# A change to a kernel

A Trainium2 kernel in raw Bass. Each change is traced through the code before it is run; then its result is given, and at the end why.

## The kernel

This version passes the check below. Parts that the changes do not touch are left out, as marked.

~~~python
from contextlib import ExitStack, nullcontext
import numpy as np
import concourse.bass as bass
from concourse import mybir
ALU = mybir.AluOpType
ACT = mybir.ActivationFunctionType
AX = mybir.AxisListType
F32 = mybir.dt.float32
F32R = mybir.dt.float32r
I32 = mybir.dt.int32
U32 = mybir.dt.uint32
P = 128
class Step:
# ... lines 14 to 20 left out
    def fixed(self):
        return self.m is None
    @property
    def number(self):
# ... lines 25 to 38 left out
    def upto(self, each, n=None):
        n = each if n is None else n
        if self.fixed:
            return self.off * each + n
        return self.m * (self.every * each) + (self.off * each + n)
def build(nc, x, decay, first, mix_k, mix_v, mix_r, wkT, wvT, wrT, woT, w1, b1, w2, b2, wgT, bg, out):
    B, T, C = x.shape
    E, _, F = w1.shape
    CC = C // P
    TC = 256
    NCH = T // TC
    TH = TC // P
    J = B * TH
    N = B * TC
    W = CC * N
    TOKENS = B * T
    BLK = 256
# ... lines 56 to 59 left out
    DUMMY = E * REGION
    REC = C + 1
    NOWHERE = 1 << 20
    FC = F // P
    PIECES = T // P
    RING = 4
# ... lines 66 to 71 stand in the diff
    x1d = nc.dram_tensor("x1_dram", (B, T, C), F32, kind="Internal").ap()
    with ExitStack() as ctx:
        def sb(name, shape, dt=F32, where=ctx):
            return where.enter_context(nc.sbuf_tensor(name, shape, dt))
        def sem(name):
            return ctx.enter_context(nc.semaphore(name))
        ident = sb("ident", [P, P])
        before = sb("before", [P, P])
# ... lines 80 to 82 left out
        decay_c = consts_c[:, 3 * CC:4 * CC]
        first_c = consts_c[:, 4 * CC:5 * CC]
# ... lines 85 to 89 left out
        dest_all = sb("dest_all", [P, NCH * J * 2], I32)
        half_neg = sb("half_neg", [P, J])
        eps_b = sb("eps_b", [P, J])
        top2 = sb("top2", [P, NCH, J, 2])
        score = sb("score", [P, NCH * J, 2])
        score_t = sb("score_t", [P, NCH * J, 2])
        pad_rec = sb("pad_rec", [P, REC])
# ... lines 97 to 100 left out
        ends_f = sb("ends_f", [1, E])
        starts_f = sb("starts_f", [1, E])
        rowbase = sb("rowbase", [1, E])
# ... lines 104 to 112 stand in the diff
        block_row = sb("block_row", [1, BLOCKS])
        row_f = sb("row_f", [1, BLOCKS])
        ex_f = sb("ex_f", [1, BLOCKS])
# ... lines 116 to 124 left out
        shift = sb("shift", [P, 2, J])
        neg_mean = sb("neg_mean", [P, J])
        stats = sb("stats", [P, J, 6])
# ... lines 128 to 133 stand in the diff
        xl = [sb(f"xl{n}", [P, CC, B, TC + 2], F32R, phase_a) for n in range(2)]
        wq = sb("wq", [P, 3, 2, 2, CC, C], F32R, phase_a)
        wo = sb("wo", [P, CC, C], F32, phase_a)
        wg = sb("wg", [P, CC, E], F32, phase_a)
        w_row = sb("w_row", [P, CC, TC], F32, phase_a)
# ... lines 139 to 159 stand in the diff
        x1T = sb("x1T", [P, CC, N], F32, phase_a)
        m8 = sb("m8", [P, J, 8], F32, phase_a)
# ... lines 162 to 173 left out
        xT_ps = ps("xT_ps", [P, CC, N], phase_a)
        k_ps = ps("k_ps", [P, CC, N], phase_a)
        vr_ps = [ps(f"vr_ps{n}", [P, N], phase_a) for n in range(2)]
# ... lines 177 to 182 left out
        wx = sb("wx", [P, 2, 2, WE], F32R)
# ... lines 184 to 206 left out
        carried = sem("carried")
        bias1_done, top2_done = sem("bias1_done"), sem("top2_done")
        consts_in, gate_in, raw_in = sem("consts_in"), sem("gate_in"), sem("raw_in")
        weights_in = [sem(f"weights_in{n}") for n in range(3)]
        consts_turned = sem("consts_turned")
        made, made2, padded = sem("made"), sem("made2"), sem("padded")
        setup_act, setup_dve = sem("setup_act"), sem("setup_dve")
        scaled = [sem(f"scaled{n}") for n in range(3)]
        w_hi, w_lo = sem("w_hi"), sem("w_lo")
        xin_in = [sem(f"xin_in{n}") for n in range(2)]
# ... lines 217 to 226 stand in the diff
        dest_done, cnt_done = sem("dest_done"), sem("cnt_done")
        x1T_done, x1T_out, lg_done = sem("x1T_done"), sem("x1T_out"), sem("lg_done")
        route, rank_done, slots = sem("route"), sem("rank_done"), sem("slots")
        rec_out = [sem(f"rec_out{n}") for n in range(2)]
# ... lines 231 to 236 stand in the diff
        tx_done, txh_done, txl_done = sem("tx_done"), sem("txh_done"), sem("txl_done")
        mm1_done, act_done = sem("mm1_done"), sem("act_done")
        aTh_done, aTl_done = sem("aTh_done"), sem("aTl_done")
        mm2_done, y_done = [sem(f"mm2_done{n}") for n in range(BH)], sem("y_done")
        exp_done, score_done = sem("exp_done"), sem("score_done")
        yy_in = [sem(f"yy_in{n}") for n in range(RING)]
        res_out = [sem(f"res_out{n}") for n in range(RING)]
        xx_in, y2_done, c_sum2 = sem("xx_in"), sem("y2_done"), sem("c_sum2")
        c_sum, c_bn, c_mv, c_var, c_rstd, c_res = (sem(n) for n in ("c_sum", "c_bn", "c_mv", "c_var", "c_rstd", "c_res"))
# ... lines 246 to 248 left out
        def chunks(eng, body):
            plain = lambda n: Step(None, n, 2, NCH)
            for n in range(-2, 2):
                body(plain(n))
            with eng.Fori(1, NCH // 2 - 1) as m:
                body(Step(m, 0, 2, NCH))
                body(Step(m, 1, 2, NCH))
            for n in range(NCH - 2, NCH + 2):
# ... lines 257 to 277 left out
        def column(i, b, k):
            at = (i.off // TH * J + b * TH + i.off % TH) * 2 + k
            return at if i.fixed else i.m * (i.every // TH * J * 2) + at
        def after(eng, semaphore, value):
            if not isinstance(value, int) or value > 0:
                eng.wait_ge(semaphore, value)
        def take_wait(eng):
            eng.sem_inc(carried, 1)
        def load_chunk(sp, to, ap, i, done):
            for b in range(B):
                sp.dma_start(to[:, b], ap[b, bass.ds(i.number * TC, TC), :].rearrange("(h p) c -> p h c", p=P)).then_inc(done, 16)
        def store_chunk(sp, ap, i, rows, done):
            for b in range(B):
                sp.dma_start(ap[b, bass.ds(i.number * TC, TC), :].rearrange("(h p) c -> p h c", p=P), rows[:, b]).then_inc(done, 16)
        def phase_b_may_start(eng):
            eng.wait_ge(table_done, 1)
            for n in range(2):
                eng.wait_ge(rec_out[n], NCH // 2 * REC_DMAS + BG)
                eng.wait_ge(x1_out[n], NCH // 2 * B * 16 + BG)
        def wscaled_of(n):
            return wscaled[n][:].rearrange("p c b t -> p (c b t)").rearrange("p (a c d) -> p a c d", a=2, c=CC)
        def scale_matrix(eng, n):
            eng.wait_ge(weights_in[n], 16)
            src = wraw[n][:].rearrange("p c b t -> p (c b t)")
            for a, factor in ((0, unmix_c), (1, mix_c)):
                for cc in range(CC):
                    eng.tensor_scalar(wscaled_of(n)[:, a, cc, :], src[:, cc * C:(cc + 1) * C], factor[:, n, cc:cc + 1], 0.0,
                                      ALU.mult, ALU.add).then_inc(scaled[n], 1)
        block = ctx.enter_context(nc.Block())
# ... lines 307 to 322 stand in the diff
            sp.dma_start(wo[:], woT.rearrange("(c p) d -> p c d", p=P)).then_inc(gate_in, 16)
            sp.dma_start(wg[:], wgT.rearrange("(c p) e -> p c e", p=P)).then_inc(gate_in, 16)
            def load_raw(e):
                sp.dma_start(raw[:, 0:W1E].rearrange("p (c f) -> p c f", c=CC),
                             w1[e].rearrange("(c p) f -> p c f", p=P)).then_inc(raw_in, 16)
                sp.dma_start(raw[:, W1E:WE].rearrange("p (c d) -> p c d", c=FC),
# ... lines 329 to 333 left out
            def step(i):
# ... lines 335 to 338 left out
                if (i - 2).exists:
                    sp.wait_ge(x1_done, (i - 2).upto(J))
# ... lines 341 to 343 left out
                if c.exists:
                    store_chunk(sp, x1d, c, rec[c.slot][:, :, 0, 0:C].rearrange("p (b h) c -> p b h c", b=B), x1_out[c.slot])
            chunks(sp, step)
            sp.wait_ge(table, 2)
            for e in range(E):
                row = sp.value_load(pad_row[0:1, e:e + 1], min_val=0, max_val=DUMMY - BLK)
                sp.dma_start(xs[bass.ds(row, BLK), :].rearrange("(h p) c -> p h c", p=P),
                             pad_rec[:].unsqueeze(1).broadcast_to([P, BH, REC])).then_inc(pads_out, 16)
            phase_b_may_start(sp)
            sp.wait_ge(weights_ready, 1)
            sp.wait_ge(rec_in[0], 16)
            load_raw(1)
            sp.dma_start(b2_b[:], b2.rearrange("(a e) c -> a (e c)", a=1).broadcast_to([P, E * C])).then_inc(bias_in, 16)
            for e in range(2, E):
                sp.wait_ge(weights_ready, e)
# ... lines 359 to 369 left out
            def load_outputs(i):
                sp.dma_start(yy[i.slot][:], ys_t[:, bass.ds(i.number * P, P), :].rearrange("b p c -> p b c")).then_inc(yy_in[i.slot], 16)
            def store_results(i):
                sp.wait_ge(c_res, i.upto(B))
                sp.dma_start(out[:, bass.ds(i.number * P, P), :].rearrange("b p c -> p b c"), res[i.slot][:]).then_inc(res_out[i.slot], 16)
# ... lines 375 to 392 left out
        def _(pool):
            pool.memset(ident[:], 0.0).then_inc(made, 1)
# ... lines 395 to 399 left out
            pool.affine_select(out=ident[:], in_=ident[:], compare_op=ALU.not_equal, fill=1.0, base=0,
# ... lines 401 to 407 left out
            for i in range(NCH):
                pool.iota(dest_all[:, i * 2 * J:(i + 1) * 2 * J], [[2 * T, B], [2 * P, TH], [1, 2]],
                          base=2 * TC * i, channel_multiplier=2).then_inc(made2, 1)
            pool.memset(xh[0][:, :, :, 0:1].bitcast(F32), 0.0).then_inc(xh_done, 1)
            pool.memset(xl[0][:, :, :, 0:1].bitcast(F32), 0.0).then_inc(xl_done, 1)
            pool.memset(pad_rec[:, 0:C], 0.0).then_inc(padded, 1)
# ... lines 414 to 422 stand in the diff
            scale_matrix(pool, 2)
            pool.iota(block_f[:], [[1, BLOCKS], [0, E]], base=0, channel_multiplier=0,
                      allow_small_or_imprecise_dtypes=True).then_inc(made, 1)
            pool.iota(block_row[:], [[BLK, BLOCKS]], base=-DUMMY, channel_multiplier=0,
                      allow_small_or_imprecise_dtypes=True).then_inc(made, 1)
            pool.wait_ge(padded, 2)
# ... lines 429 to 452 stand in the diff
                    pool.tensor_tensor(var_e[:], mv[:, :, 1], eps_b[:], ALU.add).then_inc(vare_done, 1)
                    pool.tensor_scalar(neg_mean[:], mv[:, :, 0], -1.0, 0.0, ALU.mult, ALU.add).then_inc(vare_done, 1)
# ... lines 455 to 457 left out
                    pool.tensor_tensor(shift[:, c.slot, :], neg_mean[:], rstd[:, c.slot, :], ALU.mult).then_inc(rstd_done, 1)
                c = i - 2
                if c.exists:
# ... lines 461 to 464 left out
                    for j in range(J):
                        for k in range(2):
                            n = 2 * j + k
                            pool.indirect_dma_start(
                                xs, bass.IndirectOffsetOnAxis(ap=slot_i[c.slot][:, n:n + 1], axis=0),
                                rec[c.slot][:, j, k, :], None, bounds_check=DUMMY - 1,
# ... lines 471 to 492 left out
            def norm_step(i):
# ... lines 494 to 497 left out
                pool.tensor_tensor(var_e[:, 0:B], mv_c[n][:, :, 1], eps_b[:, 0:B], ALU.add).then_inc(c_var, 1)
# ... lines 499 to 502 left out
                pool.tensor_tensor(shift_c[n][:], neg_mean[:, 0:B], rstd_c[n][:], ALU.mult).then_inc(c_rstd, 1)
            pieces(pool, norm_step)
        @block.tensor
        def _(pe):
            pe.wait_ge(made2, 7 + NCH)
            pe.wait_ge(consts_in, 5 * 16)
            pe.transpose(small_ps[:, 256:256 + 5 * CC], const_rows[:], ident[0:5 * CC, 0:5 * CC]).then_inc(consts_turned, 1)
            def turn_biases():
                pe.wait_ge(bias1_in, 16)
                pe.wait_ge(setup_dve, 1)
                pe.transpose(small_ps[:, 256:256 + E * FC], b1_rows[:], ident[0:E * FC, 0:E * FC]).then_inc(bias1_turned, 1)
            def transpose_x(c):
# ... lines 515 to 518 left out
                for cc in range(CC):
                    for j in range(J):
                        ins = pe.transpose(xT_ps[:, cc, j * P:(j + 1) * P],
                                           xin[c.slot][:, j // TH, j % TH, cc * P:(cc + 1) * P], ident[:])
                    ins.then_inc(xT_done, 1)
            def project(c, mat, oc, out_ps):
                terms = [(cc, now, a, b) for cc in range(CC) for now in range(2)
                         for a, b in ((0, xh), (0, xl), (1, xh))]
                for n, (cc, now, part, xpart) in enumerate(terms):
                    ins = pe.matmul(out_ps.rearrange("p (b t) -> p b t", b=B), wq[:, mat, now, part, cc, oc * P:(oc + 1) * P],
                                    xpart[c.slot][:, cc, :, now:now + TC],
                                    start=n == 0, stop=n == len(terms) - 1)
                return ins
            def out_project(c, b):
                for h in range(TH):
                    for cc in range(CC):
                        ins = pe.matmul(wo_ps[:, h, :], mixed[:, cc, b, h * P:(h + 1) * P], wo[:, cc, :],
                                        start=cc == 0, stop=cc == CC - 1)
                ins.then_inc(wo_done, 1)
            def score_rows(c):
                if c.exists:
                    pe.wait_ge(x1T_out, c.upto(CC))
                    pe.wait_ge(dest_done, c.upto(1))
                    pe.matmul(lg_ps, ones[0:1, :], bg_b[0:1, :].unsqueeze(1).broadcast_to([1, J, E]), start=True, stop=False)
                    for j in range(J):
                        for cc in range(CC):
                            ins = pe.matmul(lg_ps[:, j, :], x1T[:, cc, j * P:(j + 1) * P], wg[:, cc, :],
# ... lines 546 to 575 stand in the diff
                        if (i + 2).exists:
                            transpose_x(i + 2)
                    c = i - 1
                    if c.exists:
                        if n == 0:
                            if c.fixed and c.number == 0:
                                pe.wait_ge(gate_in, 48)
                            after(pe, res_done, (c - 1).upto(2))
                        else:
                            pe.wait_ge(res_done, c.upto(2, 1))
                        pe.wait_ge(mixed_done, c.upto(B, n + 1))
                        out_project(c, n)
                if i.fixed and i.number == -2:
                    turn_biases()
                if i.fixed and i.number >= NCH:
                    score_rows(i - 2)
                c = i - 2
                if c.exists:
                    pe.wait_ge(route, c.upto(ROUTE1))
                    pe.matmul(rank_ps, before[:], picks[:], start=True, stop=False)
                    for j in range(J - 1):
                        pe.matmul(rank_ps[:, j + 1:J, :], ones[:], picks[:, j:j + 1, :].broadcast_to([P, J - 1 - j, E]),
                                  start=False, stop=False)
                    pe.matmul(rank_ps, ones[:], seen[:].unsqueeze(1).broadcast_to([P, J, E]), start=False, stop=True).then_inc(rank_done, 1)
# ... lines 600 to 612 stand in the diff
                for b in range(FC // 2):
                    after(pe, act_done, (t - 1).upto(FC, 2 * b + 2))
                    for f in range(2):
                        terms = [(cc, part, a) for cc in range(CC) for part, a in ((0, xTh), (0, xTl), (1, xTh))]
                        for k, (cc, part, xpart) in enumerate(terms):
                            off = cc * F + (2 * b + f) * P
                            ins = pe.matmul(hT_ps[b][:, f, :], wx[:, s, part, off:off + P], xpart[t.slot % 2][:, cc, :],
                                            start=k == 0, stop=k == len(terms) - 1)
                    ins.then_inc(mm1_done, 1)
            def product2(t, s, h):
                terms = [(fc, a, b) for fc in range(FC) for a, b in ((aTh, 0), (aTh, 1), (aTl, 0))]
                for k, (fc, apart, part) in enumerate(terms):
                    off = W1E + fc * C
                    ins = pe.matmul(y_ps[h], apart[t.slot % 2][:, fc, h * P:(h + 1) * P], wx[:, s, part, off:off + C],
                                    start=k == 0, stop=k == len(terms) - 1)
                ins.then_inc(mm2_done[h], 1)
            used = blocks_in_use(pe)
            def block_step(t):
                u = t + 2
                if u.exists:
                    with if_used(pe, used, u):
                        pe.wait_ge(rec_in[u.slot], u.turn(16, 16))
                        after(pe, txl_done, (u - 1).upto(1))
                        for cc in range(CC):
                            for h in range(BH):
                                ins = pe.transpose(xT2_ps[:, cc, h * P:(h + 1) * P], recs[u.slot][:, h, cc * P:(cc + 1) * P], ident[:])
                        ins.then_inc(tx_done, 1)
                u = t + 1
                if u.exists:
                    with if_used(pe, used, u):
# ... lines 643 to 645 left out
                        pe.wait_ge(weights_ready, expert + 1)
# ... lines 647 to 650 left out
                if t.exists:
                    with if_used(pe, used, t):
# ... lines 653 to 659 left out
                        if t.fixed and t.number == 0:
# ... lines 661 to 664 left out
                        else:
                            full = pe.value_load(full_t[0:1, bass.ds(t.number, 1)], min_val=0, max_val=1)
# ... lines 667 to 675 left out
        def _(act):
            act.wait_ge(setup_dve, 1)
            act.activation(decay_c, decay_c, ACT.Exp).then_inc(setup_act, 1)
            def upper_weights(n):
                act.wait_ge(scaled[n], 2 * CC)
                act.activation(wq[:, n, :, 0, :, :], wscaled_of(n), ACT.Copy).then_inc(w_hi, 1)
            upper_weights(0)
# ... lines 683 to 718 stand in the diff
                    after(act, k_done, (c - 2).upto(CC))
                    if not c.fixed or c.number > 0:
# ... lines 721 to 723 left out
                    for cc in range(CC):
                        act.activation(xh[c.slot][:, cc, :, 1:TC + 1], xT_ps[:, cc, :].rearrange("p (b t) -> p b t", b=B),
                                       ACT.Copy).then_inc(xh_done, 1)
                c = i - 2
                if c.exists:
                    act.wait_ge(x1_done, c.upto(J))
# ... lines 730 to 736 stand in the diff
                                       ACT.Sigmoid).then_inc(gate_out, 1)
                if i.exists:
                    act.wait_ge(den_done, i.upto(1))
                    after(act, mixed_done, (i - 1).upto(B))
                    act.activation(r0[:], den[:], ACT.Ln).then_inc(ln_done, 1)
                    act.wait_ge(ln_done, i.upto(1))
                    act.activation(r0[:], r0[:], ACT.Exp, scale=-1.0).then_inc(r0_done, 1)
                c = i - 1
                if c.exists:
# ... lines 746 to 748 left out
                    for j in range(J):
                        act.activation(rec[c.slot][:, j, 0, 0:C], xres[c.slot][:, j // TH, j % TH, :], ACT.Identity,
                                       bias=shift[:, c.slot, j:j + 1], scale=rstd[:, c.slot, j:j + 1]).then_inc(x1_done, 1)
# ... lines 752 to 754 left out
                if i.fixed and i.number == -2:
# ... lines 756 to 760 left out
            def load_records(u):
                row = act.value_load(row_t[0:1, bass.ds(u.number, 1)], min_val=0, max_val=DUMMY)
                act.dma_start(recs[u.slot][:], xs[bass.ds(row, BLK), :].rearrange("(h p) c -> p h c", p=P)).then_inc(rec_in[u.slot], 16)
            load_records(Step(None, 0, RING, BLOCKS))
            act.wait_ge(score_done, 1)
            act.activation(score_t[:, :, 0:1], score_t[:, :, 0:1], ACT.Exp).then_inc(exp_done, 1)
            def activate(u, expert, func):
                for b in range(FC // 2 + 1):
                    if b < FC // 2:
                        act.wait_ge(mm1_done, u.upto(FC // 2, b + 1))
                        after(act, aTl_done, (u - 1).upto(FC // 2, b + 1))
                        for f in range(2):
                            act.activation(act_T[:, 2 * b + f, :], hT_ps[b][:, f, :], func,
                                           bias=b1_c[:, bass.ds(expert * FC + (2 * b + f), 1)]).then_inc(act_done, 1)
# ... lines 775 to 795 left out
            def second_outputs(i):
# ... lines 797 to 799 left out
                for b in range(B):
                    act.activation(y2[i.slot][:, b, :], yy[i.slot][:, b, C:2 * C], ACT.Copy,
                                   scale=flat[:, bass.ds(column(i, b, 1), 1)]).then_inc(y2_done, 1)
# ... lines 803 to 806 left out
            def normalise(i):
# ... lines 808 to 810 left out
                for b in range(B):
                    act.activation(res[i.slot][:, b, :], zz[i.slot][:, b, :], ACT.Identity,
                                   bias=shift_c[i.slot][:, b:b + 1], scale=rstd_c[i.slot][:, b:b + 1]).then_inc(c_res, 1)
# ... lines 814 to 817 left out
        def _(dve):
            dve.wait_ge(consts_turned, 1)
            dve.tensor_copy(consts_c[:], small_ps[:, 256:256 + 5 * CC]).then_inc(setup_dve, 1)
            dve.wait_ge(setup_dve, 1)
            dve.tensor_scalar(unmix_c[:], mix_c, -1.0, 1.0, ALU.mult, ALU.add).then_inc(setup_dve, 1)
            dve.wait_ge(setup_dve, 2)
            scale_matrix(dve, 0)
            def lower_weights(n):
                dve.wait_ge(w_hi, n + 1)
                dve.tensor_tensor(wq[:, n, :, 1, :, :], wscaled_of(n), wq[:, n, :, 0, :, :].bitcast(F32), ALU.subtract).then_inc(w_lo, 1)
            lower_weights(0)
            def finish_setup():
                lower_weights(1)
                lower_weights(2)
# ... lines 832 to 841 stand in the diff
            def stabilise(i):
                if i.fixed and i.number == 0:
                    dve.memset(o_all[:, :, :, 0:1], LOWEST).then_inc(o_carry, 1)
                else:
                    dve.wait_ge(o_done, (i - 1).upto(CC * B))
                    dve.tensor_copy(o_all[:, :, :, 0:1], o_all[:, :, :, TC:TC + 1]).then_inc(o_carry, 1)
                dve.wait_ge(o_carry, i.upto(1))
                dve.wait_ge(k_done, i.upto(CC))
                for cc in range(CC):
                    for b in range(B):
                        dve.tensor_tensor_scan(o_all[:, cc, b, 1:TC + 1], w_row[:, cc, :],
# ... lines 853 to 881 stand in the diff
                take_wait(dve)
                for j in range(J):
# ... lines 884 to 888 left out
                dve.tensor_copy(top2[:].rearrange("p i j k -> p (i j k)")[:, bass.ds(c.number * (2 * J), 2 * J)].rearrange(
# ... lines 890 to 893 left out
                dve.tensor_tensor(hot[:], expert_no[:].unsqueeze(1).unsqueeze(1).broadcast_to([P, J, 2, E]),
                                  idxf[:].unsqueeze(3).broadcast_to([P, J, 2, E]), ALU.is_equal).then_inc(route, 1)
# ... lines 896 to 918 stand in the diff
                if not c.fixed or c.number > 0:
                    dve.wait_ge(xl_done, (c - 1).upto(CC + 1))
                    dve.tensor_copy(xl[c.slot][:, :, :, 0:1],
                                    xl[1 - c.slot][:, :, :, TC:TC + 1].bitcast(F32)).then_inc(xl_done, 1)
                for cc in range(CC):
# ... lines 924 to 935 stand in the diff
                    dve.bn_stats(stats[:, j, :], xres[c.slot][:, j // TH, j % TH, :]).then_inc(bn_done, 1)
                dve.wait_ge(bn_done, c.upto(J))
# ... lines 938 to 940 left out
            def place(c):
                dve.wait_ge(rank_done, c.upto(1))
                dve.tensor_tensor(rank[:], rank_ps, region_no[:].unsqueeze(1).broadcast_to([P, J, E]), ALU.add).then_inc(slots, 1)
                dve.tensor_reduce(newly[:], picks[:].rearrange("p j e -> p e j"), AX.X, ALU.add).then_inc(slots, 1)
                dve.wait_ge(slots, c.upto(ROUTE2, 2))
                dve.tensor_tensor(spread[:], hot[:], rank[:].unsqueeze(2).broadcast_to([P, J, 2, E]), ALU.mult).then_inc(slots, 1)
                dve.wait_ge(slots, c.upto(ROUTE2, 3))
                dve.tensor_tensor(seen[:], seen[:], newly[:], ALU.add).then_inc(slots, 1)
                dve.wait_ge(slots, c.upto(ROUTE2, 4))
                dve.tensor_reduce(slot_f[:], spread[:], AX.X, ALU.add).then_inc(slots, 1)
                dve.wait_ge(slots, c.upto(ROUTE2, 5))
                dve.tensor_copy(slot_i[c.slot][:].rearrange("p (j k) -> p j k", j=J), slot_f[:]).then_inc(slots, 1)
            def label(c):
                dve.wait_ge(rec_out[c.slot], c.turn(REC_DMAS, BG))
                dve.tensor_copy(rec[c.slot][:, :, :, C:REC].bitcast(I32),
                                dest_all[:, bass.ds(c.number * (2 * J), 2 * J)].rearrange("p (j k a) -> p j k a", j=J, a=1)
# ... lines 957 to 961 left out
            def add_residual(c, b):
# ... lines 963 to 965 left out
                dve.tensor_tensor(xres[c.slot][:, b], wo_ps[:], xres[c.slot][:, b], ALU.add).then_inc(res_done, 1)
# ... lines 967 to 1090 left out
            last = Step(None, PIECES - 1, RING, PIECES)
# ... lines 1092 to 1111 left out
~~~

## The check

Each version is built for the chip and then run in the instruction-level simulator with its race detector on. The run must end, and the outputs must be finite and agree with the reference within bounds. A version can fail by a data race, a semaphore race, a deadlock, NaN or inf, wrong values, a read of memory that it has not written, or a refusal by the build. The simulator fills memory that was never written with NaN and refuses most reads of bytes that still belong to an earlier tile. The race detector takes semaphore waits and drains, with what follows from them, as order. Queue order serves between TensorE's matmuls and transposes, except in the row-tile case below; on another engine it does not order a compute instruction's write after an earlier compute instruction's read, whatever the distance. It also counts as data races, when nothing orders them, two engines on one PSUM bank and 32-partition quadrant, reads included; two matmuls from different row tiles of one tiling mode into one bank and quadrant; and two Pool instructions in which different Q7 cores both read or both write the same 16 partitions, the cores being counted from each operand's start partition. A wait on an engine's compute instruction covers its earlier compute instructions. Most reads of SBUF or PSUM bytes last written under another tensor's name are refused, padding included.

## Change 1, to the kernel above

~~~diff
--- before.py
+++ after.py
@@ -66,6 +66,7 @@
     W1E, W2E = CC * F, FC * C
     WE = W1E + W2E
     LOWEST = -1e38
+    CAP = float(2 ** 60)
     EPS = 1e-5
     xs = nc.dram_tensor("records_dram", (DUMMY + BLK, REC), F32, kind="Internal").ap()
     ys = nc.dram_tensor("expert_out_dram", (2 * TOKENS, C), F32, kind="Internal").ap()
@@ -104,9 +105,8 @@
         pad_row = sb("pad_row", [1, E], I32)
         ends = sb("ends", [1, E], I32)
         RECS = J * 2 * REC
-        staging = sb("staging", [P, max(WE, 2 * RECS)])
-        raw = staging[:, 0:WE]
-        rec = [staging[:, n * RECS:(n + 1) * RECS].rearrange("p (j k c) -> p j k c", j=J, k=2) for n in range(2)]
+        raw = sb("staging", [P, WE])
+        PIECE = WE // NCH
         block_f = sb("block_f", [1, BLOCKS, E])
         past_s = sb("past_s", [1, BLOCKS, E])
         past_e = sb("past_e", [1, BLOCKS, E])
@@ -128,6 +128,7 @@
         mv = sb("mv", [P, J, 2])
         phase_a = ExitStack()
         sb("w_slot0_place", [P, 2 * WE], F32, phase_a)
+        rec = [sb(f"rec{n}", [P, J, 2, REC], F32, phase_a) for n in range(2)]
         xin = [sb(f"xin{n}", [P, B, TH, C], F32, phase_a) for n in range(2)]
         xres = [sb(f"xres{n}", [P, B, TH, C], F32, phase_a) for n in range(2)]
         xh = [sb(f"xh{n}", [P, CC, B, TC + 2], F32R, phase_a) for n in range(2)]
@@ -139,21 +140,19 @@
         o_all = sb("o_all", [P, CC, B, TC + 1], F32, phase_a)
         p_all = sb("p_all", [P, CC, B, TC + 1], F32, phase_a)
         q_all = sb("q_all", [P, CC, B, TC + 1], F32, phase_a)
-        s_buf = sb("s_buf", [P, CC, B, TC], F32, phase_a)
-        A1 = sb("A1", [P, CC, B, TC], F32, phase_a)
-        B1 = sb("B1", [P, CC, B, TC], F32, phase_a)
-        A2 = sb("A2", [P, CC, B, TC], F32, phase_a)
-        B2 = sb("B2", [P, CC, B, TC], F32, phase_a)
+        nd = sb("nd", [P, CC, B, TC], F32, phase_a)
+        bonus = sb("bonus", [P, CC, B, TC], F32, phase_a)
+        A2 = sb("A2", [P, CC, B, TC + 1], F32, phase_a)
+        B2 = sb("B2", [P, CC, B, TC + 1], F32, phase_a)
         v = [sb(f"v{n}", [P, CC, B, TC], F32, phase_a) for n in range(2)]
         gate = [sb(f"gate{n}", [P, CC, B, TC], F32, phase_a) for n in range(2)]
-        b2v = sb("b2v", [P, CC, B, TC], F32, phase_a)
-        bv = sb("bv", [P, CC, B, TC], F32, phase_a)
+        b2v = sb("b2v", [P, CC, B, TC + 1], F32, phase_a)
         num = sb("num", [P, CC, B, TC], F32, phase_a)
         den = sb("den", [P, CC, B, TC], F32, phase_a)
         r0 = sb("r0", [P, CC, B, TC], F32, phase_a)
         newton = sb("newton", [P, CC, B, TC], F32, phase_a)
         mixed = newton
-        wraw = [s_buf, A1, B1]
+        wraw = [nd, bonus, newton]
         wscaled = [num, den, r0]
         const_rows = sb("const_rows", [5 * CC, P], F32, phase_a)
         b1_rows = sb("b1_rows", [E * FC, P], F32, phase_a)
@@ -217,10 +216,10 @@
         xres_in = [sem(f"xres_in{n}") for n in range(2)]
         xT_done, xh_done, xl_done = sem("xT_done"), sem("xh_done"), sem("xl_done")
         vr_done, k_done, v_out, gate_out = sem("vr_done"), sem("k_done"), sem("v_out"), sem("gate_out")
-        o_carry, o_done, s_done, d3_done, d2_done = (sem(n) for n in ("o_carry", "o_done", "s_done", "d3_done", "d2_done"))
-        relu_done, a1_done, b1_done, a2_done, b2_done = (sem(n) for n in ("relu_done", "a1_done", "b1_done", "a2_done", "b2_done"))
+        o_carry, o_done, nd_done, nd_opening = (sem(n) for n in ("o_carry", "o_done", "nd_done", "nd_opening"))
+        relu_done, a2_done, b2_done, bonus_done = (sem(n) for n in ("relu_done", "a2_done", "b2_done", "bonus_done"))
         qp_carry, q_done, p_done = sem("qp_carry"), sem("q_done"), sem("p_done")
-        b2v_done, bv_done, aq_done, den_done, num_done = (sem(n) for n in ("b2v_done", "bv_done", "aq_done", "den_done", "num_done"))
+        b2v_done, ev_done, den_done, num_done, gated_done = (sem(n) for n in ("b2v_done", "ev_done", "den_done", "num_done", "gated_done"))
         ln_done, r0_done, div_done, mixed_done = sem("ln_done"), sem("r0_done"), sem("div_done"), sem("mixed_done")
         wo_done, res_done, bn_done, mv_done = sem("wo_done"), sem("res_done"), sem("bn_done"), sem("mv_done")
         vare_done, rstd_done, x1_done, rec2_done = sem("vare_done"), sem("rstd_done"), sem("x1_done"), sem("rec2_done")
@@ -231,6 +230,7 @@
         x1_out = [sem(f"x1_out{n}") for n in range(2)]
         table, table_done, pads_out = sem("table"), sem("table_done"), sem("pads_out")
         bias_in, hi_done, weights_ready = sem("bias_in"), sem("hi_done"), sem("weights_ready")
+        piece_hi, piece_lo = sem("piece_hi"), sem("piece_lo")
         bias1_in, bias1_turned = sem("bias1_in"), sem("bias1_turned")
         rec_in = [sem(f"rec_in{n}") for n in range(RING)]
         y_out = [sem(f"y_out{n}") for n in range(RING)]
@@ -307,16 +307,16 @@
         @block.sync
         def _(sp):
             plain = lambda n: Step(None, n, 2, NCH)
-            for n, row in enumerate([m.rearrange("a b (c p) -> (a b c) p", p=P) for m in (mix_v, mix_r, mix_k)] +
+            for n, row in enumerate([m.rearrange("a b (c p) -> (a b c) p", p=P) for m in (mix_k, mix_v, mix_r)] +
                                     [v.rearrange("(c p) -> c p", p=P) for v in (decay, first)]):
                 sp.dma_start(const_rows[n * CC:(n + 1) * CC, :], row).then_inc(consts_in, 16)
             def load_matrix(n, w):
                 sp.dma_start(wraw[n][:].rearrange("p c b t -> p (c b t)")[:, 0:CC * C].rearrange("p (c d) -> p c d", c=CC),
                              w.rearrange("(c p) d -> p c d", p=P)).then_inc(weights_in[n], 16)
-            load_matrix(0, wvT)
+            load_matrix(0, wkT)
             load_chunk(sp, xin[0], x, plain(0), xin_in[0])
-            load_matrix(1, wrT)
-            load_matrix(2, wkT)
+            load_matrix(1, wvT)
+            load_matrix(2, wrT)
             sp.dma_start(bg_b[:], bg.rearrange("(a e) -> a e", a=1).broadcast_to([P, E])).then_inc(gate_in, 16)
             sp.dma_start(b1_rows[:], b1.rearrange("e (c p) -> (e c) p", p=P)).then_inc(bias1_in, 16)
             load_chunk(sp, xin[1], x, plain(1), xin_in[1])
@@ -414,9 +414,9 @@
             pool.memset(pad_rec[:, C:REC].bitcast(I32), NOWHERE).then_inc(padded, 1)
             def split(e):
                 pool.wait_ge(raw_in, 32 * (e + 1))
-                pool.tensor_scalar(wx[:, e % 2, 0, :], raw, 1.0, 0.0, ALU.mult, ALU.add).then_inc(hi_done, 1)
-                pool.wait_ge(hi_done, e + 1)
-                pool.tensor_tensor(wx[:, e % 2, 1, :], raw, wx[:, e % 2, 0, :].bitcast(F32),
+                pool.tensor_scalar(wx[:, e % 2, 0, :], raw[:], 1.0, 0.0, ALU.mult, ALU.add).then_inc(hi_done, 1)
+                pool.wait_ge(hi_done, e)
+                pool.tensor_tensor(wx[:, e % 2, 1, :], raw[:], wx[:, e % 2, 0, :].bitcast(F32),
                                    ALU.subtract).then_inc(weights_ready, 1)
             pool.wait_ge(setup_dve, 2)
             scale_matrix(pool, 1)
@@ -429,24 +429,17 @@
             for n in range(2):
                 pool.dma_start(xs[DUMMY + 64 * n:DUMMY + 64 * n + 64, :], pad_rec[64 * n:64 * n + 64, :]).then_inc(rec_out[n], 16)
             pool.wait_ge(raw_in, 32)
-            pool.tensor_scalar(wx[:, 0, 0, :], raw, 1.0, 0.0, ALU.mult, ALU.add).then_inc(hi_done, 1)
-            pool.wait_ge(hi_done, 1)
-            pool.tensor_tensor(wx[:, 0, 1, :], raw, wx[:, 0, 0, :].bitcast(F32), ALU.subtract).then_inc(weights_ready, 1)
+            def split_piece(i):
+                at = bass.ds(i.number * PIECE, PIECE)
+                last = i.fixed and i.number == NCH - 1
+                pool.wait_ge(o_carry, i.upto(1))
+                pool.tensor_copy(wx[:, 0, 0, at], raw[:, at]).then_inc(piece_hi, 1)
+                pool.wait_ge(piece_hi, i.upto(1))
+                pool.tensor_tensor(wx[:, 0, 1, at], raw[:, at], wx[:, 0, 0, at].bitcast(F32),
+                                   ALU.subtract).then_inc(weights_ready if last else piece_lo, 1)
             def step(i):
                 if i.exists:
-                    pool.wait_ge(b2_done, i.upto(1))
-                    pool.wait_ge(v_out, i.upto(CC))
-                    after(pool, p_done, (i - 1).upto(CC * B))
-                    pool.tensor_tensor(b2v[:], B2[:], v[i.slot][:], ALU.mult).then_inc(b2v_done, 1)
-                    pool.wait_ge(b1_done, i.upto(1))
-                    after(pool, num_done, (i - 1).upto(2))
-                    pool.tensor_tensor(bv[:], B1[:], v[i.slot][:], ALU.mult).then_inc(bv_done, 1)
-                    pool.wait_ge(a1_done, i.upto(1))
-                    pool.wait_ge(q_done, i.upto(CC * B))
-                    after(pool, mixed_done, (i - 1).upto(B))
-                    pool.tensor_tensor(den[:], A1[:], q_all[:, :, :, 0:TC], ALU.mult).then_inc(aq_done, 1)
-                    pool.wait_ge(aq_done, i.upto(1))
-                    pool.tensor_tensor(den[:], den[:], B1[:], ALU.add).then_inc(den_done, 1)
+                    split_piece(i)
                 c = i - 1
                 if c.exists:
                     pool.wait_ge(mv_done, c.upto(J))
@@ -546,30 +539,34 @@
                                             start=False, stop=j == J - 1 and cc == CC - 1)
                     ins.then_inc(lg_done, 1)
             def step(i):
-                for n in range(CC):
-                    c = i + 1
-                    if c.exists:
-                        if n == 0:
-                            if c.fixed and c.number == 0:
-                                pe.wait_ge(w_lo, 1)
-                            pe.wait_ge(xl_done, c.upto(CC + 1))
+                c = i + 1
+                if c.exists:
+                    if c.fixed and c.number == 0:
+                        pe.wait_ge(w_lo, 1)
+                    pe.wait_ge(xl_done, c.upto(CC + 1))
+                    after(pe, nd_done, i.upto(CC))
+                    for oc in range(CC):
+                        project(c, 0, oc, k_ps[:, oc, :]).then_inc(k_done, 1)
+                    if c.fixed and c.number == 0:
+                        pe.wait_ge(w_lo, 2)
+                    for n in range(CC):
                         after(pe, gate_out, i.upto(CC, n + 1))
-                        project(c, 0, n, vr_ps[n][:]).then_inc(vr_done, 1)
-                    c = i - 2
-                    if c.exists and n == CC - 1:
-                        pe.wait_ge(x1_done, c.upto(J))
-                        for cc in range(CC):
-                            for j in range(J):
-                                ins = pe.transpose(xT_ps[:, cc, j * P:(j + 1) * P],
-                                                   rec[c.slot][:, j, 0, cc * P:(cc + 1) * P], ident[:])
-                            ins.then_inc(x1T_done, 1)
+                        project(c, 1, n, vr_ps[n][:]).then_inc(vr_done, 1)
+                c = i - 2
+                if c.exists:
+                    pe.wait_ge(x1_done, c.upto(J))
+                    for cc in range(CC):
+                        for j in range(J):
+                            ins = pe.transpose(xT_ps[:, cc, j * P:(j + 1) * P],
+                                               rec[c.slot][:, j, 0, cc * P:(cc + 1) * P], ident[:])
+                        ins.then_inc(x1T_done, 1)
                 for n in range(CC):
                     c = i + 1
                     if c.exists:
                         if c.fixed and c.number == 0:
-                            pe.wait_ge(w_lo, 2)
+                            pe.wait_ge(w_lo, 3)
                         pe.wait_ge(v_out, c.upto(CC, n + 1))
-                        project(c, 1, n, vr_ps[n][:]).then_inc(vr_done, 1)
+                        project(c, 2, n, vr_ps[n][:]).then_inc(vr_done, 1)
                     if n == 0:
                         if not i.fixed or i.number < NCH:
                             score_rows(i - 2)
@@ -600,13 +597,6 @@
                     if c.fixed and c.number == NCH - 1:
                         pe.wait_ge(slots, c.upto(ROUTE2, 4))
                         pe.matmul(cnt_ps, ones[:], seen[:], start=True, stop=True).then_inc(cnt_done, 1)
-                c = i + 1
-                if c.exists:
-                    if c.fixed and c.number == 0:
-                        pe.wait_ge(w_lo, 3)
-                    after(pe, d2_done, i.upto(1))
-                    for oc in range(CC):
-                        project(c, 2, oc, k_ps[:, oc, :]).then_inc(k_done, 1)
             chunks(pe, step)
             phase_b_may_start(pe)
             def product1(t, s):
@@ -683,36 +673,30 @@
             def copy_v(c, cc):
                 act.wait_ge(vr_done, c.upto(2 * CC, cc + 1))
                 if cc == 0:
-                    after(act, bv_done, (c - 2).upto(1))
+                    after(act, ev_done, (c - 2).upto(1))
                 act.activation(v[c.slot][:, cc], vr_ps[cc][:].rearrange("p (b t) -> p b t", b=B), ACT.Copy).then_inc(v_out, 1)
             def step(i):
+                if i.exists:
+                    act.wait_ge(nd_done, i.upto(CC))
+                    after(act, p_done, (i - 1).upto(1))
+                    act.activation(A2[:, :, :, 1:TC + 1], nd[:], ACT.Relu, scale=-1.0).then_inc(relu_done, 1)
+                    act.activation(B2[:, :, :, 1:TC + 1], nd[:], ACT.Relu).then_inc(relu_done, 1)
+                    act.wait_ge(relu_done, i.upto(2, 1))
+                    act.activation(A2[:, :, :, 1:TC + 1], A2[:, :, :, 1:TC + 1], ACT.Exp, scale=-1.0).then_inc(a2_done, 1)
+                    act.wait_ge(relu_done, i.upto(2))
+                    act.activation(B2[:, :, :, 1:TC + 1], B2[:, :, :, 1:TC + 1], ACT.Exp, scale=-1.0).then_inc(b2_done, 1)
+                    after(act, num_done, (i - 1).upto(1))
+                    for cc in range(CC):
+                        act.activation(bonus[:, cc], nd[:, cc], ACT.Exp, scale=-1.0, bias=first_c[:, cc:cc + 1]).then_inc(bonus_done, 1)
                 c = i + 1
                 if c.exists:
-                    copy_v(c, 0)
-                if i.exists:
-                    act.wait_ge(s_done, i.upto(CC))
-                    after(act, num_done, (i - 1).upto(2, 1))
-                    after(act, den_done, (i - 1).upto(1))
-                    act.activation(A1[:], s_buf[:], ACT.Relu).then_inc(relu_done, 1)
-                    act.activation(B1[:], s_buf[:], ACT.Relu, scale=-1.0).then_inc(relu_done, 1)
+                    for cc in range(CC):
+                        copy_v(c, cc)
                 c = i - 2
                 if c.exists:
                     for cc in range(CC):
                         act.wait_ge(x1T_done, c.upto(CC, cc + 1))
                         act.activation(x1T[:, cc, :], xT_ps[:, cc, :], ACT.Copy).then_inc(x1T_out, 1)
-                if i.exists:
-                    act.wait_ge(d3_done, i.upto(1))
-                    for cc in range(CC):
-                        act.activation(A2[:, cc], A2[:, cc], ACT.Exp, bias=decay_c[:, cc:cc + 1]).then_inc(a2_done, 1)
-                    act.wait_ge(d2_done, i.upto(1))
-                    act.activation(B2[:], B2[:], ACT.Exp).then_inc(b2_done, 1)
-                c = i + 1
-                if c.exists:
-                    copy_v(c, 1)
-                if i.exists:
-                    act.wait_ge(relu_done, i.upto(2))
-                    act.activation(B1[:], B1[:], ACT.Exp, scale=-1.0).then_inc(b1_done, 1)
-                    act.activation(A1[:], A1[:], ACT.Exp, scale=-1.0).then_inc(a1_done, 1)
                 c = i + 2
                 if c.exists:
                     act.wait_ge(xT_done, c.upto(CC))
@@ -730,7 +714,7 @@
                     act.activation(rec[c.slot][:, :, 1, 0:C], rec[c.slot][:, :, 0, 0:C], ACT.Copy).then_inc(rec2_done, 1)
                 c = i + 1
                 if c.exists:
-                    after(act, mixed_done, (c - 2).upto(B))
+                    after(act, gated_done, (c - 2).upto(1))
                     for cc in range(CC):
                         act.wait_ge(vr_done, c.upto(2 * CC, CC + cc + 1))
                         act.activation(gate[c.slot][:, cc], vr_ps[cc][:].rearrange("p (b t) -> p b t", b=B),
@@ -832,10 +816,12 @@
                 dve.wait_ge(setup_act, 1)
                 dve.tensor_scalar(decay_c, decay_c, -1.0, None, ALU.mult).then_inc(setup_dve, 1)
                 dve.wait_ge(setup_dve, 3)
+                dve.tensor_tensor(first_c, first_c, decay_c, ALU.add).then_inc(setup_dve, 1)
+                dve.memset(A2[:, :, :, 0:1], 0.0).then_inc(setup_dve, 1)
                 for cc in range(CC):
                     dve.tensor_copy(w_row[:, cc, :], decay_c[:, cc:cc + 1].broadcast_to([P, TC])).then_inc(setup_dve, 1)
                 dve.memset(seen[:], 0.0).then_inc(setup_dve, 1)
-                dve.wait_ge(setup_dve, 4 + CC)
+                dve.wait_ge(setup_dve, 6 + CC)
                 dve.wait_ge(made2, 7 + NCH)
                 dve.wait_ge(bias1_turned, 1)
                 dve.tensor_copy(b1_c[:], small_ps[:, 256:256 + E * FC]).then_inc(bias1_done, 1)
@@ -853,29 +839,28 @@
                                                k_ps[:, cc, b * TC:(b + 1) * TC], o_all[:, cc, b, 0:1],
                                                ALU.add, ALU.max).then_inc(o_done, 1)
                 dve.wait_ge(o_done, i.upto(CC * B))
-                after(dve, relu_done, (i - 1).upto(2))
+                after(dve, bonus_done, (i - 1).upto(CC))
+                opening = i.fixed and i.number == 0
                 for cc in range(CC):
-                    dve.scalar_tensor_tensor(out=s_buf[:, cc], in0=k_ps[:, cc, :].rearrange("p (b t) -> p b t", b=B),
-                                             scalar=first_c[:, cc:cc + 1], in1=o_all[:, cc, :, 0:TC],
-                                             op0=ALU.add, op1=ALU.subtract).then_inc(s_done, 1)
-                dve.tensor_tensor(A2[:], o_all[:, :, :, 0:TC], o_all[:, :, :, 1:TC + 1], ALU.subtract).then_inc(d3_done, 1)
-                after(dve, b2v_done, (i - 1).upto(1))
-                dve.tensor_tensor(B2[:], k_ps[:].rearrange("p c (b t) -> p c b t", b=B), o_all[:, :, :, 1:TC + 1],
-                                  ALU.subtract).then_inc(d2_done, 1)
+                    dve.scalar_tensor_tensor(out=nd[:, cc], in0=o_all[:, cc, :, 0:TC], scalar=decay_c[:, cc:cc + 1],
+                                             in1=k_ps[:, cc, :].rearrange("p (b t) -> p b t", b=B),
+                                             op0=ALU.add, op1=ALU.subtract).then_inc(nd_opening if opening else nd_done, 1)
+                if opening:
+                    dve.wait_ge(nd_opening, CC)
+                    for cc in range(CC):
+                        dve.tensor_scalar(nd[:, cc, :, 0:1].rearrange("p b t -> p (b t)"), first_c[:, cc:cc + 1].broadcast_to([P, B]),
+                                          0.0, None, ALU.min).then_inc(nd_done, 1)
             def divide(c):
                 dve.wait_ge(r0_done, c.upto(1))
                 after(dve, wo_done, (c - 1).upto(2))
                 dve.tensor_tensor(newton[:], den[:], r0[:], ALU.mult).then_inc(div_done, 1)
-                dve.wait_ge(div_done, c.upto(3, 1))
+                dve.wait_ge(div_done, c.upto(2, 1))
                 dve.scalar_tensor_tensor(out=newton[:], in0=newton[:], scalar=2.0, in1=r0[:],
                                          op0=ALU.subtract, op1=ALU.mult).then_inc(div_done, 1)
-                dve.wait_ge(div_done, c.upto(3, 2))
-                dve.wait_ge(num_done, c.upto(2))
-                dve.tensor_tensor(newton[:], num[:], newton[:], ALU.mult).then_inc(div_done, 1)
-                dve.wait_ge(div_done, c.upto(3))
-                dve.wait_ge(gate_out, c.upto(CC))
+                dve.wait_ge(div_done, c.upto(2))
+                dve.wait_ge(gated_done, c.upto(1))
                 for b in range(B):
-                    dve.scalar_tensor_tensor(out=mixed[:, :, b, :], in0=newton[:, :, b, :], scalar=-1.0, in1=gate[c.slot][:, :, b, :],
+                    dve.scalar_tensor_tensor(out=mixed[:, :, b, :], in0=newton[:, :, b, :], scalar=-1.0, in1=num[:, :, b, :],
                                              op0=ALU.mult, op1=ALU.mult).then_inc(mixed_done, 1)
             def choose(c):
                 dve.wait_ge(lg_done, c.upto(1))
@@ -896,23 +881,22 @@
                 dve.wait_ge(route, c.upto(ROUTE1, 2 + 2 * J))
                 dve.tensor_tensor(picks[:], hot[:, :, 0, :], hot[:, :, 1, :], ALU.add).then_inc(route, 1)
             def accumulate(i):
-                dve.wait_ge(a2_done, i.upto(CC))
+                if i.fixed and i.number == 0:
+                    dve.memset(B2[:, :, :, 0:1], 0.0).then_inc(qp_carry, 1)
+                    dve.memset(b2v[:, :, :, 0:1], 0.0).then_inc(qp_carry, 1)
+                else:
+                    dve.wait_ge(p_done, (i - 1).upto(1))
+                    dve.tensor_copy(B2[:, :, :, 0:1], q_all[:, :, :, TC:TC + 1]).then_inc(qp_carry, 1)
+                    dve.tensor_copy(b2v[:, :, :, 0:1], p_all[:, :, :, TC:TC + 1]).then_inc(qp_carry, 1)
                 dve.wait_ge(b2_done, i.upto(1))
-                if i.fixed and i.number == 0:
-                    dve.memset(q_all[:, :, :, 0:1], 0.0).then_inc(qp_carry, 1)
-                    dve.memset(p_all[:, :, :, 0:1], 0.0).then_inc(qp_carry, 1)
-                else:
-                    dve.wait_ge(aq_done, (i - 1).upto(1))
-                    dve.tensor_copy(q_all[:, :, :, 0:1], q_all[:, :, :, TC:TC + 1]).then_inc(qp_carry, 1)
-                    dve.tensor_copy(p_all[:, :, :, 0:1], p_all[:, :, :, TC:TC + 1]).then_inc(qp_carry, 1)
+                dve.wait_ge(v_out, i.upto(CC))
+                dve.tensor_tensor(b2v[:, :, :, 1:TC + 1], B2[:, :, :, 1:TC + 1], v[i.slot][:], ALU.mult).then_inc(b2v_done, 1)
+                row = lambda a: a[:].rearrange("p c b t -> p (c b t)")
+                dve.wait_ge(a2_done, i.upto(1))
                 dve.wait_ge(qp_carry, i.upto(2))
-                for all_, add, done in ((q_all, B2, q_done), (p_all, b2v, p_done)):
-                    if all_ is p_all:
-                        dve.wait_ge(b2v_done, i.upto(1))
-                    for cc in range(CC):
-                        for b in range(B):
-                            dve.tensor_tensor_scan(all_[:, cc, b, 1:TC + 1], A2[:, cc, b, :], add[:, cc, b, :],
-                                                   all_[:, cc, b, 0:1], ALU.mult, ALU.add).then_inc(done, 1)
+                dve.tensor_tensor_scan(row(q_all), row(A2), row(B2), 0.0, ALU.mult, ALU.add).then_inc(q_done, 1)
+                dve.wait_ge(b2v_done, i.upto(1))
+                dve.tensor_tensor_scan(row(p_all), row(A2), row(b2v), 0.0, ALU.mult, ALU.add).then_inc(p_done, 1)
             def lower_halves(c):
                 dve.wait_ge(xh_done, c.upto(CC + 1))
                 after(dve, k_done, (c - 2).upto(CC))
@@ -924,12 +908,18 @@
                     dve.tensor_tensor(xl[c.slot][:, cc, :, 1:TC + 1], xT_ps[:, cc, :].rearrange("p (b t) -> p b t", b=B),
                                       xh[c.slot][:, cc, :, 1:TC + 1].bitcast(F32), ALU.subtract).then_inc(xl_done, 1)
             def numerator(i):
-                dve.wait_ge(a1_done, i.upto(1))
-                dve.wait_ge(p_done, i.upto(CC * B))
-                dve.tensor_tensor(num[:], A1[:], p_all[:, :, :, 0:TC], ALU.mult).then_inc(num_done, 1)
-                dve.wait_ge(num_done, i.upto(2, 1))
-                dve.wait_ge(bv_done, i.upto(1))
-                dve.tensor_tensor(num[:], num[:], bv[:], ALU.add).then_inc(num_done, 1)
+                dve.wait_ge(bonus_done, i.upto(CC))
+                dve.wait_ge(q_done, i.upto(1))
+                dve.scalar_tensor_tensor(out=den[:], in0=bonus[:], scalar=CAP, in1=q_all[:, :, :, 0:TC],
+                                         op0=ALU.min, op1=ALU.add).then_inc(den_done, 1)
+                dve.scalar_tensor_tensor(out=bonus[:], in0=bonus[:], scalar=CAP, in1=v[i.slot][:],
+                                         op0=ALU.min, op1=ALU.mult).then_inc(ev_done, 1)
+                dve.wait_ge(ev_done, i.upto(1))
+                dve.wait_ge(p_done, i.upto(1))
+                dve.tensor_tensor(num[:], bonus[:], p_all[:, :, :, 0:TC], ALU.add).then_inc(num_done, 1)
+                dve.wait_ge(num_done, i.upto(1))
+                dve.wait_ge(gate_out, i.upto(CC))
+                dve.tensor_tensor(num[:], num[:], gate[i.slot][:], ALU.mult).then_inc(gated_done, 1)
             def statistics(c):
                 dve.wait_ge(res_done, c.upto(2))
                 for j in range(J):
~~~

### Trace

1. The hunks, in order.
   - Constants: adds `CAP` = 2^60.
   - `staging` becomes `raw` [P, WE], and `PIECE` is added. `rec` becomes two phase_a tensors.
   - SBUF: `s_buf`, `A1`, `B1`, `bv` leave. `nd` and `bonus` enter. `A2`, `B2`, `b2v` grow to TC+1 columns. `wraw` becomes [nd, bonus, newton].
   - Semaphores: `nd_done`, `nd_opening`, `bonus_done`, `ev_done`, `gated_done`, `piece_hi`, `piece_lo` enter, and the old ones leave.
   - SP: matrix order becomes k, v, r.
   - Pool: `split` waits `hi_done` e. Slot 0 of `wx` is split in NCH pieces. The products leave Pool.
   - PE: k is projected first, into `k_ps`, then v and r into `vr_ps`.
   - ACT: relu and exp from `nd`, and the bonus.
   - DVE: setup folds decay into first. `stabilise`, `divide`, `accumulate` and `numerator` are rewritten.

2. `split(e)`: does `hi_done` still count right? The piece loop uses `piece_hi`, so `split(1)` makes `hi_done` 1 and waits 1, and `split(2)` waits 2. `weights_ready` gets 1 from the last piece only, when `i.fixed and i.number == NCH - 1`. The last chunk is in the unrolled tail, so the count holds. SP's `load_raw(1)` waits `weights_ready` 1, and a wait on that Pool instruction covers the earlier piece reads. Closed.

3. `rec` now lies in phase_a, in bytes that phase B reuses. `phase_b_may_start` waits `rec_out[n]` and `x1_out[n]` in full, which covers the DMA reads. `wx` slot 0 keeps its place because `w_slot0_place` is still first. Space: `rec` adds 2*RECS words, two W-sized tensors go, and `staging` may shrink. F is not printed, so the total cannot be formed.

4. Matrix order: consts are mix_k, mix_v, mix_r, and matrices 0, 1, 2 are wkT, wvT, wrT. `scale_matrix` uses `factor[:, n, ...]`, so each matrix meets its own mix. PE waits `w_lo` 1, 2, 3 for k, v, r. `lower_weights(1)` is in `finish_setup`, which waits `bias1_turned`. PE makes that in step -2, before step -1 waits `w_lo` 2. No cycle there.

5. `setup_dve`: 3 after decay is negated, then first, the A2 memset, CC row copies and `seen`. That is 3+1+1+CC+1 = 5+CC by those lines, while the wait asks 6+CC. The old wait was 4+CC with 3 + CC + 1, which agrees exactly. The new additions are two, so 6+CC is needed to match. Recount: the first two increments are `consts_c` and `unmix_c`, decay makes 3, `first_c` 4, A2 5, row copies 5+CC, `seen` 6+CC. The sum above was slipped by one; 6+CC is right.

6. Arithmetic. `nd` = o[t] + w - k[t], with w the negated decay. A2 = exp(-relu(-nd)) = exp(o[t]+w-o[t+1]). B2 = exp(-relu(nd)) = exp(k[t]-o[t+1]). `bonus` = exp(-nd + first + w) = exp(first + k - o[t]). Chunk 0, column 0 would have nd near -1e38 and exp infinite, but the opening writes min(first', 0) there, so `bonus` is finite. With p = q = 0 the ratio is v. Correct.

7. The flat scan: A2 column 0 of each row is 0, and B2 and `b2v` column 0 hold the carry, so the state becomes the carry at each row start. Column 0 is written by the memset at chunk 0 and by the copies after. The A2 memset is behind `setup_dve` 6+CC. Correct.

8. `nd_done`: chunk 0 gives CC from the opening's `tensor_scalar` (the subtractions go to `nd_opening`), other chunks give CC. PE waits `nd_done` upto(CC) of chunk i before k of i+1 overwrites `k_ps`. ACT's steps: `bonus`(i) needs `nd_done`(i); DVE's `nd`(i) needs `bonus_done`(i-1); v copies of i+1 come after. There is no cycle in the printed order.

9. Buffer reuse across chunks. A2 and B2 on ACT wait `p_done` of i-1, which covers the q scan and the `b2v` product. `bonus` on ACT waits `num_done` of i-1. `v` waits `ev_done` of c-2. `gate` waits `gated_done` of c-2. `q_all` is overwritten after DVE waits `qp_carry` 2(i+1), whose copies are later in the DVE queue than the `den` read of i-1, so that read is covered. `num`(i) follows a wait on `ev_done`(i), which covers the earlier `mixed` reads. These close, given that the unseen DVE step runs chunk i-1's functions first.

10. Inside `numerator`, the two neighbours are:
   `dve.scalar_tensor_tensor(out=den[:], in0=bonus[:], ...).then_inc(den_done, 1)`
   `dve.scalar_tensor_tensor(out=bonus[:], in0=bonus[:], scalar=CAP, in1=v[i.slot][:], ...).then_inc(ev_done, 1)`
   The first reads all of `bonus`, the second writes all of `bonus`. Is there a wait between? None: the waits before the pair are on `bonus_done` and `q_done`, and both are met before the `den` instruction completes. The next wait, on `ev_done`, comes after the write. For chunk 0, `den_done` goes 0 to 1 by the first instruction, and DVE never waits on it before the second.

11. Does anything else order them? The check states that queue order on an engine other than TensorE does not order a write after an earlier read, whatever the distance. The Trainium skill's VectorE page describes a flush between ops as a start-to-start gap, not a visibility fence. It measures stale same-engine read-after-write, not this write-after-read, so the check's own rule decides. The second op's in-place read and write of `bonus` is one instruction and is harmless; the pair is not. This is met at chunk 0 on every schedule.

12. Remaining places. `divide`: `div_done` is counted 2 per chunk with waits at 1 and 2, and the sign is -1/den times -1 times gated `num`, correct. `numerator`'s in-place `num` waits `num_done` first. ACT's in-place exps wait `relu_done` 1 and 2. Only the `bonus` pair lacks its wait. The `(b t)` merge on a strided one-column slice depends on the builder and is not judged.

13. Weighing: arithmetic and counts hold, and no deadlock was found. The write of `bonus` after the unordered read by the `den` instruction is certain at the first chunk. The forecast is a data race.

Verdict before the run: it fails with a data race (chance of passing: 8 in 100).

### Result

The version passed the check. It also gave the right result on a Trainium2 chip.

## Why change 1 passed

A near version failed with a data race:

~~~text
RaceCondition: Single-core race (core 0)
WRITE(staging) without proper synchronization with prior op READ(staging) which is Pool instruction #40, but this WRITE is only synchronized with Pool instructions through #34.
Prior Instruction I-579 :  PL TensorTensor wait:S[hi_done]>=1 out=[dt.float32r@wx_set+4096:[[16384, 128], [1, 4096]]] in=[dt.float32@staging_set:[[4112, 128], [1, 4096]], dt.float32@wx_set:[[16384, 128], [1, 4096]]] op=AluOpType.subtract  update:S[weights_ready]++1
Current Instruction I-10391 : DVE TensorCopy wait:S[rec_out0]>=16 out=[dt.int32@staging_set+256:[[4112, 128], [257, 8]]] in=[dt.int32@dest_all_set:[[64, 128], [1, 8]]]  update:S[dest_done]++1
~~~

From that version to this one (the hunks that bear on the fault; 7 others are left out):

~~~diff
--- before.py
+++ after.py
@@ -106,7 +106,6 @@
         ends = sb("ends", [1, E], I32)
         RECS = J * 2 * REC
-        staging = sb("staging", [P, max(WE, 2 * RECS)])
-        raw = staging[:, 0:WE]
-        rec = [staging[:, n * RECS:(n + 1) * RECS].rearrange("p (j k c) -> p j k c", j=J, k=2) for n in range(2)]
+        raw = sb("staging", [P, WE])
+        PIECE = WE // NCH
         block_f = sb("block_f", [1, BLOCKS, E])
         past_s = sb("past_s", [1, BLOCKS, E])
@@ -130,4 +129,5 @@
         phase_a = ExitStack()
         sb("w_slot0_place", [P, 2 * WE], F32, phase_a)
+        rec = [sb(f"rec{n}", [P, J, 2, REC], F32, phase_a) for n in range(2)]
         xin = [sb(f"xin{n}", [P, B, TH, C], F32, phase_a) for n in range(2)]
         xres = [sb(f"xres{n}", [P, B, TH, C], F32, phase_a) for n in range(2)]
~~~

The easiest break was the old aliasing of `rec` and `raw` inside `staging`. In the near version Pool's one-shot split still read `staging` (I-579, in the message) while `label` wrote record fields there (I-10391). That write, which waits `rec_out0` >= 16, was synchronized with Pool only through #34, the read being #40. The check gives this rule: a wait on a Pool compute instruction covers Pool's earlier compute instructions; `rec_out0` is raised here by a Pool DMA.

In the kernel before the change, DVE's p scan waited `b2v_done`, a Pool product queued after the split, which likely covered the read. Moving the products to DVE removed that wait. Here `rec = [sb(f"rec{n}", ..., phase_a) ...]` separates the bytes from `raw = sb("staging", [P, WE])`, so the pieces can spread over all chunks.

`bonus` also holds the product, and ACT's refill waits `num_done`, which covers its last reader. `newton` as `wraw[2]` is safe: `lower_weights(2)` waits `w_hi`, behind `scaled[2]`.

The `den` read and in-place `bonus` write have no printed wait between them, yet no race was reported. Likely the write is tied to its own instruction's read of the same elements, which queues behind the earlier read; no run isolates this.

The trace in hindsight. Step 10 is right that no wait stands between the two instructions. Step 11 went wrong: it took the write of `dve.scalar_tensor_tensor(out=bonus[:], in0=bonus[:], ...)` as a sure race with the `den` read and called the instruction's own in-place access "harmless" without asking what its read does for order. Step 13 repeated this as certain and forecast a data race from it. The stated rule on queue order does read that way, and the run did not bear it out for this pair. The printed code shows that both instructions read `bonus` over the same pattern, and the Trainium skill calls the VectorE queue strict FIFO; that made a real overwrite implausible, though not the checker's verdict certain.

Step 3 treated `rec` only as a phase B reuse. It never compared `label`'s `rec_out` wait with Pool's reads of `raw`, the hazard the split of `staging` removes. No step checked `newton` in `wraw`. Step 5 first summed 3+1+1+CC+1 as 5+CC; it is 6+CC, and its recount is right.

To carry over. When work moves off an engine, list the waits on it that disappear, and check whether any of them also ordered an aliased buffer. For a same-engine in-place update after a read of the same elements, do not call the race certain.
